# A change to a kernel

A Trainium2 kernel in raw Bass. Each change is traced through the code before it is run; then its result is given, and at the end why.

## The inputs

From the reference program:

~~~python
kernel_name = 'mk_perceiver_d1_seqx_r4_9c2898'
~~~

The reference program's inputs, by name, type and shape:

~~~text
x: float32 [16, 64, 1024]
ctx_4096: float32 [16, 1024, 1024]
L0_xattn_x1_scale: float32 [1]
L0_xattn_x1_zp: float32 [1]
L0_xattn_x2_scale: float32 [1]
L0_xattn_x2_zp: float32 [1]
L0_attn_Wqkv: float32 [1024, 1088]
L0_attn_Wo: float32 [1024, 1024]
L0_ffn_weight: float32 [1024, 1024]
L0_ffn_bias: float32 [1024]
L0_ffn_gate_w: float32 [8, 1024]
L0_ffn_in_channel_scale: float32 [8, 1024]
L0_ffn_out_channel_scale: float32 [8, 1024]
~~~

## The kernel

This version passes the check below. Parts that the changes do not touch are left out, as marked.

~~~python
from contextlib import ExitStack
import numpy as np
import concourse.bass as bass
from concourse import mybir
F32 = mybir.dt.float32
F16 = mybir.dt.float16
BF16 = mybir.dt.bfloat16
U8 = mybir.dt.uint8
FP8 = mybir.dt.float8e4
I16 = mybir.dt.int16
I32 = mybir.dt.int32
ALU = mybir.AluOpType
ACT = mybir.ActivationFunctionType
AX = mybir.AxisListType
P = 128
B, S, H = 16, 64, 1024
TILES = B * S // P
NH, D = 32, 32
NQKV = NH * D + 2 * D
KT = H // P
E = 8
HALF = 512
EPS = 1e-5
NEG_INF = -1e30
SCALE = float(D) ** -0.5
C_W, C_LN, C_ATT, C_XS = 256.0, 1024.0, 16.0, 16.0
ITEMS = 8
RING = 4
# ... lines 29 to 31 left out
UNITS = 66
# ... lines 33 to 40 left out
def wo_rows(wo):
    halves = wo.reshape(2, 2, 2, 2, 2, D, H).transpose(3, 0, 2, 1, 4, 5, 6)
    return halves.reshape(NH * D, H)
class Step:
# ... lines 45 to 50 stand in the diff
    def __init__(self, i):
        self.i = i
# ... lines 53 to 60 stand in the diff
        return (self.used + self.names.index(name)) % 2
# ... lines 62 to 67 left out
class Chain:
    def __init__(self, e, sem):
        self.e, self.sem, self.n = e, sem, 0
    def link(self, ins):
        ins.then_inc(self.sem, 1)
        self.n += 1
        self.e.wait_ge(self.sem, self.n)
# ... lines 75 to 79 left out
def at_least(e, sem, value):
    if value > 0:
        e.wait_ge(sem, value)
def build(nc, x, context, s1_in, z1_in, s2_in, z2_in, wqkv, wo, w_t, bias, gate_t, in_scale,
          out_scale, alibi, part_mask, pair_mask, out):
    ctx = ExitStack()
    with ctx:
        def sb(name, shape, dt):
            return ctx.enter_context(nc.sbuf_tensor(name, shape, dt))
# ... lines 89 to 96 stand in the diff
        insc = sb("insc", [4 * E, H], F16)
        outsc = sb("outsc", [4 * E, H], F16)
        ident = sb("ident", [P, P], F32)
        ident_h = sb("ident_h", [P, P], F16)
        mask_sb = sb("mask_sb", [4 * E, 2], F32)
# ... lines 102 to 108 stand in the diff
        (qR1, qR2, qZi, qF, qZ2s, qS12, qC, qKf, qT1, qT2) = (qpar[:, k:k + 1] for k in range(10))
        zi32 = sb("zi32", [P, 1], I32)
        ring = sb("ring", [P, RING, 2 * H], F32)
# ... lines 112 to 115 left out
        X = [sb(f"X{k}", [P, H], F32) for k in range(2)]
        XN = sb("XN", [P, H], F32)
        X2 = sb("X2", [P, H], F32)
        XL = sb("XL", [P, H], F32)
# ... lines 120 to 122 left out
        T16 = [sb(f"T16_{p}", [P, KT, P], F16) for p in ("hi", "lo")]
        ln2T = sb("ln2T", [P, KT, P], F32)
        attT = [sb(f"attT_{p}", [P, KT, P], F16) for p in ("hi", "lo")]
        k_sb = sb("k_sb", [P, P], F32)
        qT = [sb(f"qT_{p}", [P, 2, KT, S], F16) for p in ("hi", "lo")]
        kbd = [sb(f"kbd_{p}", [P, 2, 2 * S], F16) for p in ("hi", "lo")]
        vbd = [sb(f"vbd_{p}", [P, 2, UNITS], F16) for p in ("hi", "lo")]
        Pr = sb("Pr", [P, 2, NH // 2 * S], F32)
        PT = [sb(f"PT_{p}", [P, 2, HALF], F16) for p in ("hi", "lo")]
        tok = sb("tok", [P, H], F32)
# ... lines 133 to 139 stand in the diff
        rcp = sb("rcp", [P, 4, 2], F32)
        rt = sb("rt", [P, 4 * E], F32)
        rstack = sb("rstack", [P, 4, E], F16)
        rT = sb("rT", [4 * E, P], F16)
        C = ctx.enter_context(nc.psum_tensor("C", [P, 2, HALF], F32))
        T = ctx.enter_context(nc.psum_tensor("T", [P, 2, HALF], F32))
        R = ctx.enter_context(nc.psum_tensor("R", [P, 4, HALF], F32))
        s_quant = sem("s_quant")
        s_const = sem("s_const")
        s_alibi = sem("s_alibi")
        s_bias = sem("s_bias")
# ... lines 151 to 156 stand in the diff
        s_prep = sem("s_prep")
        s_prepa = sem("s_prepa")
        s_whi = sem("s_whi")
        s_wlo = sem("s_wlo")
# ... lines 161 to 163 left out
        s_rstd = [sem(f"s_rstd{k}") for k in range(3)]
# ... lines 165 to 171 left out
        s_t1hi = sem("s_t1hi")
# ... lines 173 to 210 left out
        s_free = [sem(f"s_free{k}") for k in range(2)]
# ... lines 212 to 216 left out
        ctx_v = context.rearrange("b (p k) n -> b p (k n)", k=KT)
# ... lines 218 to 227 stand in the diff
            e.tensor_tensor(rows, rows, mx[:, b, 8 * h:8 * h + 8].unsqueeze(2).broadcast_to([P, 8, S]),
                            ALU.subtract).then_inc(s_sub[b], 1)
        def attT_half(part, h):
            return attT[part][:, 4 * h:4 * h + 4, :].rearrange("p g (b t) -> p b g t", b=2)
        in_raw = X2[0:4 * E, :]
        out_raw = ln2T[0:4 * E, :, :].rearrange("p k t -> p (k t)")
        block = ctx.enter_context(nc.Block())
        @block.sync
        def _(e):
# ... lines 237 to 272 stand in the diff
        dq = 1.0 / (C_W * C_LN)
        @block.gpsimd
        def _(e):
            chain = Chain(e, s_pool)
            link = chain.link
            e.memset(rs[:, 3:4], 0.0).then_inc(s_warm, 1)
            e.memset(bfill[:, BRING * H // 2:], BASE_PAIR).then_inc(s_fill, 1)
# ... lines 280 to 283 left out
            for m in vbd:
# ... lines 285 to 299 stand in the diff
                high, low = (mask_sb[:, n:n + 1].broadcast_to([4 * E, H]) for n in range(2))
                link(e.tensor_tensor(raw, raw, sc[:, :], ALU.subtract))
                link(e.tensor_tensor(raw, raw, low, ALU.mult))
                link(e.tensor_tensor(sc[:, :], sc[:, :], high, ALU.mult))
                e.tensor_tensor(sc[:, :], sc[:, :], raw, ALU.add).then_inc(s_prep, 1)
            def first_half(s):
                if s.middle:
# ... lines 307 to 313 stand in the diff
                        e.wait_ge(s_fe, (s.i - 2) * 2 + n + 1)
                        if n == 0:
# ... lines 316 to 327 stand in the diff
                    e.wait_ge(s_xl2, s.i)
                    e.tensor_tensor(X2[:, :], X2[:, :], bias_sb[:, :], ALU.add).then_inc(s_x2b, 1)
                if s.next:
                    e.wait_ge(s_row, s.i + 2)
                    at_least(e, s_x2, s.i * 2)
# ... lines 333 to 340 stand in the diff
            def hi_part(dst, src, scale, done):
                e.activation(dst, src, ACT.Identity, scale=scale).then_inc(done, 1)
            def load_x(s):
                at_least(e, s_xc, s.i + 1)
                e.dma_start(XN[:, :], x_v[s.i + 1:s.i + 2].rearrange("o p h -> (o p) h"))\
                    .then_inc(s_x, 16)
            def conv(t, c):
                slot, use = c % RING, uses(t, c)
                e.wait_ge(s_ld[slot], (use + 1) * 16)
                before = (t - 1) * 4 + 4 if c < 2 else (t - 1) * 4 + c // 2 + 1
# ... lines 351 to 372 stand in the diff
                e.wait_ge(s_sub[b], m * 2 + h + 1)
                e.activation(Pr[:, b, cols], Pr[:, b, cols], ACT.Exp).then_inc(s_exp, 1)
# ... lines 375 to 385 left out
            def pt_hi(s, h, b):
                n = (s.i - 1) * 4 + 2 * h + b
                e.wait_ge(s_PT, n + 1)
                at_least(e, s_pv, n - 1)
                hi_part(PT[0][:, b, :], T[:, s.bank(f"PT{h}{b}"), :], 1.0, s_pthi)
            def ta_hi(s, h):
# ... lines 392 to 394 left out
                e.activation(attT_half(0, h), T[:, s.bank(f"Ta{h}"), :]
                             .rearrange("p (b g t) -> p b g t", b=2, t=S),
                             ACT.Identity, scale=C_ATT).then_inc(s_tahi, 1)
            def t1_hi(s, c):
                e.wait_ge(s_T1, s.i * 2 + c + 1)
# ... lines 400 to 406 stand in the diff
                e.activation(k_sb[:, :].rearrange("p (r d) -> p r d", r=4),
                             C[:, 0, 0:D].unsqueeze(1).broadcast_to([P, 4, D]), ACT.Identity,
                             scale=dq).then_inc(s_k, 1)
# ... lines 410 to 422 left out
            def q_hi(s, c):
                e.wait_ge(s_qT, s.i * 2 + c + 1)
                if c == 0:
                    at_least(e, s_sc, s.i * 2)
                hi_part(qT[0][:, :, 4 * c:4 * c + 4, :].rearrange("p b g t -> p b (g t)"),
# ... lines 428 to 433 stand in the diff
                                        T[:, s.bank("Tk"), 0:P].rearrange("p (b k) -> p b k", b=2),
                                        ACT.Identity, scale=pair_sb[:, j:j + 1])
                last.then_inc(s_khi, 1)
            def t0_copy(s):
                bank = s.bank("T0")
                e.wait_ge(s_T0, s.i + 2)
                at_least(e, s_ctx, s.i * 4 + 4)
                e.activation(aT[:, :, :].rearrange("p k t -> p (k t)"), T[:, bank, :].bitcast(F16),
                             ACT.Identity).then_inc(s_free[bank], 1)
            def router_exp(s):
                m = s.i - 1
                e.wait_ge(s_nmx, m + 1)
                e.activation(rt[:, E:2 * E], rt[:, 0:E], ACT.Exp, bias=rs[:, 0:1]).then_inc(s_rexp, 1)
            def rt_copy(s):
                m = s.i - 1
                e.wait_ge(s_rT, m + 1)
                at_least(e, s_os, m)
                hi_part(rT[:, :], T[0:4 * E, s.bank("rT"), :].bitcast(F16)[:, 0:P], 1.0,
                        s_free[s.bank("rT")])
            def xs_hi(s, c):
# ... lines 454 to 456 left out
                    e.wait_ge(s_qT, s.i * 2 + 2)
# ... lines 458 to 482 stand in the diff
                    conv(s.i, 6)
                if b:
                    outscale_copy(s)
                if m:
                    exp(s, 0, 0)
# ... lines 488 to 498 stand in the diff
                    exp(s, 1, 1)
                    pt_hi(s, 1, 0)
                    pt_hi(s, 1, 1)
                if f:
# ... lines 503 to 575 stand in the diff
                    xs_hi(s, 1)
            run_steps(first_half, second_half)
        @block.vector
        def _(e):
            chain = Chain(e, s_dve)
            link = chain.link
            def lo_part(dst, src, hi, scale, done):
                if scale == 1.0:
                    e.tensor_tensor(dst, src, hi, ALU.subtract).then_inc(done, 1)
                else:
                    e.scalar_tensor_tensor(dst, src, scale, hi, ALU.mult, ALU.subtract)\
                        .then_inc(done, 1)
            e.memset(bfill[:, 0:BRING * H // 2], BASE_PAIR).then_inc(s_fill, 1)
            e.wait_ge(s_quant, 4 * 16)
            link(e.reciprocal(qR2, qS2))
            link(e.tensor_scalar(qZ2s, qZ2, BASE, None, ALU.add))
            e.tensor_tensor(qS12, qS1, qS2, ALU.mult).then_inc(s_prep, 1)
# ... lines 593 to 602 left out
            link(e.tensor_copy(zfrac[:, 1, :], qT1.broadcast_to([P, S])))
# ... lines 604 to 621 stand in the diff
                for h in halves:
                    half_stats(k, src, h)
                e.sem_inc(s_step, 1)
# ... lines 625 to 631 stand in the diff
                t = s.i + 1
# ... lines 633 to 639 stand in the diff
                link(e.tensor_scalar(aq, tok[:, :], qR1, qZ1, ALU.mult, ALU.add))
# ... lines 641 to 646 left out
            def stats0(s):
                e.wait_ge(s_x, (s.i + 2) * 16)
                stats(0, XN)
            def x1(s):
# ... lines 651 to 653 left out
                e.scalar_tensor_tensor(src[:, :], C[:, :, :].rearrange("p a n -> p (a n)"), qS12,
                                       src[:, :], ALU.mult, ALU.add).then_inc(s_x1, 1)
                e.wait_ge(s_x1, s.i + 1)
                stats(1, src)
            def norm1(s):
                if s.back:
                    e.wait_ge(s_y, (s.i - 1) * 2)
                norm(1, s.i, X[s.i % 2], lambda ins: ins.then_inc(s_xl1, 1))
            def t1_lo(s, c):
                bank = s.bank(f"T1{c}")
# ... lines 664 to 670 stand in the diff
                    for h in range(2):
# ... lines 672 to 676 left out
            def q_lo(s, c):
                e.wait_ge(s_qhi, s.i * 2 + c + 1)
                hi, lo = (t[:, :, 4 * c:4 * c + 4, :].rearrange("p b g t -> p b (g t)") for t in qT)
                lo_part(lo, R[:, 2 + c, :].rearrange("p (b q) -> p b q", b=2), hi, dq, s_qlo)
            def k_lo(s):
# ... lines 682 to 689 left out
                last.then_inc(s_free[bank], 1)
            def scores_in(t, h, b):
                e.wait_ge(s_sc, t * 2 + b + 1)
                if t == 0:
                    e.wait_ge(s_alibi, 16)
                at_least(e, s_PT, t * 4)
                cols = slice(h * HALF, (h + 1) * HALF)
                e.scalar_tensor_tensor(Pr[:, b, cols], R[:, 2 * b + h, :], SCALE, alibi_sb[:, cols],
                                       ALU.mult, ALU.add).then_inc(s_stt, 1)
            def row_max(t, h, b):
                e.wait_ge(s_stt, t * 4 + 2 * h + b + 1)
                e.tensor_reduce(mx[:, b, 8 * h:8 * h + 8], Pr[:, b, h * HALF:(h + 1) * HALF]
                                .rearrange("p (g k) -> p g k", k=S), AX.X, ALU.max).then_inc(s_mx, 1)
# ... lines 703 to 748 left out
            def router_max(s):
                m, bank = s.i - 1, s.bank("rl")
                e.wait_ge(s_rl, m + 1)
                e.tensor_copy(rt[:, 0:E], T[:, bank, 0:E]).then_inc(s_free[bank], 1)
                e.wait_ge(s_free[bank], s.turn("rl") + 1)
                e.tensor_reduce(rs[:, 0:1], rt[:, 0:E], AX.X, ALU.max, negate=True).then_inc(s_nmx, 1)
# ... lines 755 to 765 left out
            def xs(s, c):
                m, bank, sl = s.i - 1, s.bank(f"is{c}"), slice(4 * c, 4 * c + 4)
                e.wait_ge(s_is, m * 2 + c + 1)
                rows = ln2T[:, sl, :].rearrange("p k t -> p (k t)")
                e.scalar_tensor_tensor(rows, T[:, bank, :], C_XS, rows, ALU.mult, ALU.mult)\
                    .then_inc(s_xs, 1)
            def xs_lo(s, c):
                m, bank, sl = s.i - 1, s.bank(f"is{c}"), slice(4 * c, 4 * c + 4)
                e.wait_ge(s_xshi, m * 2 + c + 1)
                lo_part(T16[1][:, sl, :], ln2T[:, sl, :], T16[0][:, sl, :], 1.0, s_free[bank])
            def result(s, n):
# ... lines 777 to 780 left out
                e.scalar_tensor_tensor(XL[:, cols], R[:, 2 + n, :], 1.0 / C_XS, XL[:, cols],
                                       ALU.mult, ALU.mult).then_inc(s_fe, 1)
            def first_half(s):
                f, m, b = s.front, s.middle, s.back
# ... lines 785 to 846 stand in the diff
                    v_lo(s)
# ... lines 848 to 867 stand in the diff
                if f:
# ... lines 869 to 883 left out
        def _(e):
# ... lines 885 to 909 left out
            def context(t, pair, s=None):
# ... lines 911 to 930 left out
                products(1, rows(1), False, pair == 3).then_inc(s_ctx, 1)
# ... lines 932 to 936 left out
            def t1(s):
                e.wait_ge(s_xl1, s.i + 1)
                for c in range(2):
                    transposes(s, f"T1{c}", [XL[:, k * P:(k + 1) * P] for k in range(4 * c, 4 * c + 4)],
                               s_T1)
            def kv(s, ks=range(KT)):
                if k_low(ks):
                    emptied(s, "T10")
                    emptied(s, "T11")
# ... lines 946 to 952 stand in the diff
                    last.then_inc(s_kv, 1)
            def query(s, n, ks=range(KT)):
                if n == 0 and k_low(ks):
                    at_least(e, s_an, s.i * 4)
                for k in ks:
                    rows = [t[:, k, :].rearrange("p (b t) -> p b t", b=2) for t in T16]
                    for g in range(4):
                        dst = R[:, 2 + n, :].rearrange("p (b g t) -> p g b t", b=2, t=S)[:, g]
# ... lines 961 to 969 left out
            def tk(s):
                e.wait_ge(s_k, s.i + 1)
                transposes(s, "Tk", [k_sb[:, :]], s_Tk)
# ... lines 973 to 1009 left out
            def ta(s, h):
                e.wait_ge(s_an, (s.i - 1) * 4 + 2 * h + 2)
                transposes(s, f"Ta{h}", [tok[:, b * HALF + n * P:b * HALF + (n + 1) * P]
                                         for b in range(2) for n in (2 * h, 2 * h + 1)], s_Ta)
            def project(s, n, ks):
# ... lines 1015 to 1018 left out
                if not k_low(ks) and n == 0:
# ... lines 1020 to 1026 stand in the diff
                if k == KT - 1:
                    last.then_inc(s_wo, 1)
            def t2(s):
                m = s.i - 1
                e.wait_ge(s_xl2, m + 1)
                for c in range(2):
                    transposes(s, f"T2{c}", [XL[:, k * P:(k + 1) * P] for k in range(4 * c, 4 * c + 4)],
                               s_T2)
# ... lines 1035 to 1042 left out
            def router_t(s):
                bank = bank_for(s, "rT")
                e.wait_ge(s_rst, s.i)
                e.transpose(T[0:4 * E, bank, :].bitcast(F16)[:, 0:P],
                            rstack[:, :, :].rearrange("p a e -> p (a e)"), ident_h[:, :])\
                    .then_inc(s_rT, 1)
# ... lines 1049 to 1059 left out
            def outscale(s, n):
                bank = s.last_bank(1 - n)
                e.wait_ge(s_free[bank], s.turns_before(bank))
# ... lines 1063 to 1068 left out
                if n == 1:
                    ins.then_inc(s_os, 1)
            def ffn(s, n, ks):
                for k in ks:
                    for part in range(2):
                        last = e.matmul(R[:, 2 + n, :], T16[part][:, k, :],
                                        sgn[:, k, n * HALF:(n + 1) * HALF],
# ... lines 1076 to 1083 stand in the diff
                    outscale(s, 0)
# ... lines 1085 to 1105 left out
                if m:
                    project(s, 0, low)
# ... lines 1108 to 1146 stand in the diff
                if n:
# ... lines 1148 to 1165 left out
    high = (np.arange(4 * E) // E % 2 == 0).astype(np.float32)
    arrays["part_mask"] = np.stack([high, 1 - high], axis=1)
    first = (np.arange(P) // D % 2 == 0).astype(np.float32)
# ... lines 1169 to 1177 left out
~~~

## The check

Each version is built for the chip and then run in the instruction-level simulator with its race detector on. The run must end, and the outputs must be finite and agree with the reference within bounds. A version can fail by a data race, a semaphore race, a deadlock, NaN or inf, wrong values, a read of memory that it has not written, or a refusal by the build. The simulator fills memory that was never written with NaN and refuses most reads of bytes that still belong to an earlier tile.

## Change 1, to the kernel above

~~~diff
--- before.py
+++ after.py
@@ -45,6 +45,13 @@
     T_ORDER = [("M", "PT00"), ("M", "PT01"), ("M", "PT10"), ("M", "PT11"), ("M", "Ta0"), ("M", "Ta1"),
                ("F", "T10"), ("F", "T11"), ("M", "T20"), ("M", "T21"), ("F", "Tk"), ("M", "rl"),
                ("N", "T0"), ("M", "rT"), ("M", "is0"), ("M", "is1")]
+    T_ORDER_1 = [("M", "PT00"), ("M", "PT01"), ("M", "PT10"), ("M", "PT11"), ("F", "T10"), ("F", "T11"),
+                 ("M", "Ta0"), ("M", "Ta1"), ("F", "Tk"), ("N", "T0"), ("M", "T20"), ("M", "T21"),
+                 ("M", "rl"), ("M", "rT"), ("M", "is0"), ("M", "is1")]
+    T_ORDER_0 = [("F", "T10"), ("F", "T11"), ("N", "T0"), ("F", "Tk")]
+    @classmethod
+    def order(cls, i):
+        return {0: cls.T_ORDER_0, 1: cls.T_ORDER_1}.get(i, cls.T_ORDER)
     @staticmethod
     def stages(i):
         return {"N": i + 1 < TILES, "F": 0 <= i < TILES, "M": 1 <= i <= TILES}
@@ -53,8 +60,8 @@
         has = self.stages(i)
         self.next, self.front, self.middle = has["N"], has["F"], has["M"]
         self.back = i >= 2
-        self.names = [n for r, n in self.T_ORDER if has[r]]
-        self.used = sum(self.stages(k)[r] for k in range(-1, i) for r, _ in self.T_ORDER)
+        self.names = [n for r, n in self.order(i) if has[r]]
+        self.used = sum(self.stages(k)[r] for k in range(-1, i) for r, _ in self.order(k))
     def is_step(self, *steps):
         return self.i in steps
     def bank(self, name):
@@ -89,8 +96,12 @@
         def sem(name):
             return ctx.enter_context(nc.semaphore(name))
         Wqkv = [sb(f"Wqkv_{p}", [P, KT, NQKV], F16) for p in ("hi", "lo")]
-        Wo = [sb(f"Wo_{p}", [P, KT, H], F16) for p in ("hi", "lo")]
+        Wo_hl = sb("Wo", [P, 2, KT, H], F16)
+        Wo = [Wo_hl[:, p] for p in range(2)]
         sgn = sb("sgn", [P, KT, H], FP8)
+        under_wo = Wo_hl[:, :, :, :].rearrange("p a k n -> p (a k n)").bitcast(F32)
+        under_sgn = sgn[:, :, :].rearrange("p k n -> p (k n)").bitcast(F32)
+        wqkv_raw = [under_wo[:, k * NQKV:(k + 1) * NQKV] for k in range(KT - 1)] + [under_sgn[:, 0:NQKV]]
         alibi_sb = sb("alibi_sb", [P, NH // 2 * S], F32)
         bias_sb = sb("bias_sb", [P, H], F32)
         gate_sb = sb("gate_sb", [P, KT, E], F32)
@@ -102,7 +113,7 @@
         pair_sb = sb("pair_sb", [P, 2], F32)
         zfrac = sb("zfrac", [P, 3, S], BF16)
         zflag = sb("zflag", [P, 1], I32)
-        consts = sb("consts", [P, 4], F32)
+        consts = sb("consts", [P, 2], F32)
         quant = sb("quant", [P, 4], F32)
         (qS1, qZ1, qS2, qZ2) = (quant[:, k:k + 1] for k in range(4))
         qpar = sb("qpar", [P, 10], F32)
@@ -133,7 +144,7 @@
         st = [sb(f"st{k}", [P, 2, 6], F32) for k in range(3)]
         small = sb("small", [P, 21], F32)
         mv = [small[:, 2 * k:2 * k + 2] for k in range(3)]
-        rstd = [small[:, 6 + 3 * k:9 + 3 * k] for k in range(3)]
+        rstd = [small[:, 6 + 2 * k:8 + 2 * k] for k in range(3)]
         rowsum = small[:, 15:17]
         rs = small[:, 17:21]
         mx = sb("mx", [P, 2, 16], F32)
@@ -151,6 +162,7 @@
         s_warm = sem("s_warm")
         s_ld = [sem(f"s_ld{k}") for k in range(RING)]
         s_rf = [sem(f"s_rf{k}") for k in range(RING)]
+        s_lw = [sem(f"s_lw{k}") for k in range(KT)]
         s_x = sem("s_x")
         s_out = sem("s_out")
         s_init = sem("s_init")
@@ -218,10 +230,12 @@
         wqkv_v = wqkv.rearrange("(k p) n -> p k n", p=P)
         wo_v = wo.rearrange("(k p) n -> p k n", p=P)
         wt_v = w_t.rearrange("(k p) n -> p k n", p=P)
-        pieces = {0: [("qkv", k) for k in range(KT)],
-                  1: [("wo", k) for k in range(KT // 2)] + [("ffn", k) for k in range(KT // 2)]}
         def uses(t, c):
-            return t * 2 + c // RING + (0, 2, 4)[min(t, 2)]
+            return t * 2 + c // RING + (2 if t > 1 else 0)
+        def weight_uses(kind):
+            return uses(1, ITEMS - 1) + {"wo": 1, "ffn": 2}[kind]
+        def weight_piece(k):
+            return ring[:, k, :].rearrange("p (k n) -> p k n", k=2)
         def subtract_max(e, t, h, b):
             rows = Pr[:, b, h * HALF:(h + 1) * HALF].rearrange("p (g k) -> p g k", k=S)
             e.wait_ge(s_mx, t * 4 + 2 * h + b + 1)
@@ -237,36 +251,38 @@
             def load_piece(slot, use, dst, src):
                 at_least(e, s_rf[slot], use)
                 e.dma_start(dst, src).then_inc(s_ld[slot], 16)
-            e.dma_start(quant[:, 0:1], s1_in.rearrange("(o c) -> o c", o=1).broadcast_to([P, 1]))\
-                .then_inc(s_quant, 16)
-            e.dma_start(quant[:, 1:2], z1_in.rearrange("(o c) -> o c", o=1).broadcast_to([P, 1]))\
-                .then_inc(s_quant, 16)
-            e.dma_start(quant[:, 2:3], s2_in.rearrange("(o c) -> o c", o=1).broadcast_to([P, 1]))\
-                .then_inc(s_quant, 16)
-            e.dma_start(quant[:, 3:4], z2_in.rearrange("(o c) -> o c", o=1).broadcast_to([P, 1]))\
-                .then_inc(s_quant, 16)
+            def load_context(t, first, count):
+                for c in range(first, first + count):
+                    pair, b = divmod(c, 2)
+                    src = ctx_v[t * 2 + b:t * 2 + b + 1, :, pair * 2 * H:(pair + 1) * 2 * H]
+                    load_piece(c % RING, uses(t, c), ring[:, c % RING, :],
+                               src.rearrange("o p n -> (o p) n"))
+            def load_constants():
+                for dst, src in ((mask_sb[:, :], part_mask), (pair_sb[:, :], pair_mask),
+                                 (gate_sb[:, :, :], gate_t.rearrange("(k p) e -> p k e", p=P))):
+                    e.dma_start(dst, src).then_inc(s_const, 16)
+                for dst, src in ((in_raw, in_scale), (out_raw, out_scale)):
+                    for k in range(4):
+                        e.dma_start(dst[k * E:(k + 1) * E, :], src).then_inc(s_const, 16)
             def first_half(s):
                 if not s.front:
                     return
+                load_context(s.i, 0, 4)
+                if s.is_step(0):
+                    load_constants()
                 if s.is_step(1):
+                    e.dma_start(alibi_sb[:, :], alibi).then_inc(s_alibi, 16)
+                load_context(s.i, 4, 4)
+                if s.is_step(0):
+                    for k in range(KT):
+                        e.dma_start(wqkv_raw[k], wqkv_v[:, k, :]).then_inc(s_lw[k], 16)
+                if s.is_step(1):
+                    for k in range(KT // 2):
+                        load_piece(k, weight_uses("wo"), weight_piece(k), wo_v[:, 2 * k:2 * k + 2, :])
+                    for k in range(KT // 2):
+                        load_piece(k, weight_uses("ffn"), weight_piece(k), wt_v[:, 2 * k:2 * k + 2, :])
                     e.dma_start(bias_sb[:, :], bias.rearrange("(o n) -> o n", o=1)
                                 .broadcast_to([P, H])).then_inc(s_bias, 16)
-                for c in range(ITEMS):
-                    pair, b = divmod(c, 2)
-                    src = ctx_v[s.i * 2 + b:s.i * 2 + b + 1, :, pair * 2 * H:(pair + 1) * 2 * H]
-                    load_piece(c % RING, uses(s.i, c), ring[:, c % RING, :],
-                               src.rearrange("o p n -> (o p) n"))
-                if s.is_step(*pieces):
-                    for n, (kind, k) in enumerate(pieces[s.i]):
-                        slot = n % RING
-                        if kind == "qkv":
-                            dst, src = ring[:, slot, 0:NQKV], wqkv_v[:, k, :]
-                        else:
-                            dst = ring[:, slot, :].rearrange("p (k n) -> p k n", k=2)
-                            src = (wo_v if kind == "wo" else wt_v)[:, 2 * k:2 * k + 2, :]
-                        load_piece(slot, uses(s.i, ITEMS - 1) + 1 + n // RING, dst, src)
-                if s.is_step(0):
-                    e.dma_start(alibi_sb[:, :], alibi).then_inc(s_alibi, 16)
             run_steps(first_half, lambda s: None)
             e.wait_ge(s_out, 16 * TILES)
         SMALL_CONST = 16 * (3 + 8)
@@ -285,15 +301,14 @@
                 link(e.memset(m[:, :, :], 0.0))
             for h in range(2):
                 link(e.memset(vbd[0][h * S:(h + 1) * S, :, 2 * D + h:2 * D + h + 1], 1.0))
-            for k, value in enumerate((-0.5, EPS, 1.0, C_LN)):
+            for k, value in enumerate((-0.5, EPS)):
                 link(e.memset(consts[:, k:k + 1], value))
             e.nop().then_inc(s_init, 1)
-            def inv_std(k, t, factor):
+            def inv_std(k, t):
                 e.wait_ge(s_st[k], t + 1)
                 link(e.tensor_tensor(rstd[k][:, 0:1], mv[k][:, 1:2], consts[:, 1:2], ALU.add))
-                link(e.tensor_tensor(rstd[k][:, 1:2], rstd[k][:, 0:1], consts[:, 0:1], ALU.pow))
-                e.tensor_tensor(rstd[k][:, 2:3], rstd[k][:, 1:2], consts[:, factor:factor + 1],
-                                ALU.mult).then_inc(s_rstd[k], 1)
+                e.tensor_tensor(rstd[k][:, 1:2], rstd[k][:, 0:1], consts[:, 0:1], ALU.pow)\
+                    .then_inc(s_rstd[k], 1)
             def prepare_scales(k):
                 raw, sc = ((in_raw, insc), (out_raw, outsc))[k]
                 e.wait_ge(s_prepa, k + 1)
@@ -307,7 +322,7 @@
                     subtract_max(e, s.i - 1, 0, 1)
                     subtract_max(e, s.i - 1, 1, 1)
                 if s.is_step(1):
-                    prepare_scales(1)
+                    inv_std(1, s.i)
                 for n in range(2):
                     if s.back:
                         cols = slice(n * HALF, (n + 1) * HALF)
@@ -316,12 +331,12 @@
                             e.wait_ge(s_x2b, s.i - 1)
                         e.tensor_tensor(X2[:, cols], X2[:, cols], XL[:, cols], ALU.add).then_inc(s_y, 1)
             def second_half(s):
-                if s.front:
-                    inv_std(1, s.i, 3)
+                if s.front and not s.is_step(1):
+                    inv_std(1, s.i)
                 if s.next:
-                    inv_std(0, s.i + 1, 2)
+                    inv_std(0, s.i + 1)
                 if s.middle:
-                    inv_std(2, s.i - 1, 2)
+                    inv_std(2, s.i - 1)
                 if s.middle:
                     if s.is_step(1):
                         e.wait_ge(s_bias, 16)
@@ -333,8 +348,9 @@
                     e.tensor_tensor(X[(s.i + 1) % 2][:, :], XN[:, :],
                                     rowsum[:, 1:2].broadcast_to([P, H]), ALU.add)\
                         .then_inc(s_xc, 1)
-                if s.is_step(0):
+                if s.is_step(-1):
                     prepare_scales(0)
+                    prepare_scales(1)
             run_steps(first_half, second_half)
         @block.scalar
         def _(e):
@@ -351,22 +367,20 @@
                 at_least(e, s_ctx, before if c < BRING else t * 4 + 1)
                 e.activation(b8[:, c % BRING, :], ring[:, slot, :], ACT.Identity, scale=qR2,
                              bias=qZ2).then_inc(s_rf[slot], 1)
-            def weights(s, wanted, first=0, count=KT):
-                for n, (kind, k) in enumerate(pieces[s.i]):
-                    slot = n % RING
-                    if kind != wanted or not first <= k < first + count:
-                        continue
-                    e.wait_ge(s_ld[slot], (uses(s.i, ITEMS - 1) + 2 + n // RING) * 16)
-                    if kind == "qkv":
-                        dst, src, f, sc = Wqkv[0][:, k, :], ring[:, slot, 0:NQKV], ACT.Identity, C_W
-                    else:
-                        src = ring[:, slot, :].rearrange("p (k n) -> p k n", k=2)
-                        dst = (Wo[0] if kind == "wo" else sgn)[:, 2 * k:2 * k + 2, :]
-                        f, sc = (ACT.Identity, C_W) if kind == "wo" else (ACT.Sign, 1.0)
-                    if kind == "ffn":
-                        e.activation(dst, src, f, scale=sc, saturate=False).then_inc(s_rf[slot], 1)
-                    else:
-                        e.activation(dst, src, f, scale=sc).then_inc(s_whi, 1)
+            def wqkv_hi(first, count):
+                for k in range(first, first + count):
+                    e.wait_ge(s_lw[k], 16)
+                    e.activation(Wqkv[0][:, k, :], wqkv_raw[k], ACT.Identity, scale=C_W).then_inc(s_whi, 1)
+            def wo_hi(k):
+                e.wait_ge(s_ld[k], (weight_uses("wo") + 1) * 16)
+                if k == 0:
+                    e.wait_ge(s_wlo, KT)
+                e.activation(Wo[0][:, 2 * k:2 * k + 2, :], weight_piece(k), ACT.Identity, scale=C_W)\
+                    .then_inc(s_whi, 1)
+            def sign(k):
+                e.wait_ge(s_ld[k], (weight_uses("ffn") + 1) * 16)
+                e.activation(sgn[:, 2 * k:2 * k + 2, :], weight_piece(k), ACT.Sign, scale=1.0,
+                             saturate=False).then_inc(s_rf[k], 1)
             def exp(s, h, b):
                 m = s.i - 1
                 cols = slice(h * HALF, (h + 1) * HALF)
@@ -400,7 +414,7 @@
                 if c == 0:
                     at_least(e, s_ffn, (s.i - 1) * 2)
                 hi_part(T16[0][:, 4 * c:4 * c + 4, :].rearrange("p k t -> p (k t)"),
-                        T[:, s.bank(f"T1{c}"), :], 1.0, s_t1hi)
+                        T[:, s.bank(f"T1{c}"), :], C_LN, s_t1hi)
             def kv_copy(s):
                 e.wait_ge(s_kv, s.i + 1)
                 at_least(e, s_Tk, s.i)
@@ -428,6 +442,8 @@
                         R[:, 2 + c, :].rearrange("p (b q) -> p b q", b=2), dq, s_qhi)
             def k_hi(s):
                 e.wait_ge(s_Tk, s.i + 1)
+                if s.is_step(0):
+                    e.wait_ge(s_const, SMALL_CONST)
                 at_least(e, s_sc, s.i * 2)
                 for j in range(2):
                     last = e.activation(kbd[0][:, :, j * S:(j + 1) * S],
@@ -458,25 +474,20 @@
                 if c == 0 and not s.front:
                     e.wait_ge(s_ffn, m * 2)
                 hi_part(T16[0][:, 4 * c:4 * c + 4, :], ln2T[:, 4 * c:4 * c + 4, :], 1.0, s_xshi)
-            def prepare_scales():
-                e.wait_ge(s_const, SMALL_CONST)
-                e.activation(insc[:, :], in_raw, ACT.Identity).then_inc(s_prepa, 1)
-                e.activation(outsc[:, :], out_raw, ACT.Identity).then_inc(s_prepa, 1)
+            for n, scalar in enumerate((s1_in, z1_in, s2_in, z2_in)):
+                e.dma_start(quant[:, n:n + 1], scalar.rearrange("(o c) -> o c", o=1).broadcast_to([P, 1]))\
+                    .then_inc(s_quant, 16)
             load_x(Step(-1))
             e.wait_ge(s_warm, 1)
             e.wait_ge(s_fill, 2)
             e.activation(rs[:, 2:3], rs[:, 3:4], ACT.Identity)
             e.wait_ge(s_prep, 1)
-            def load_constants():
-                for dst, src in ((mask_sb[:, :], part_mask), (pair_sb[:, :], pair_mask),
-                                 (gate_sb[:, :, :], gate_t.rearrange("(k p) e -> p k e", p=P))):
-                    e.dma_start(dst, src).then_inc(s_const, 16)
-                for dst, src in ((in_raw, in_scale), (out_raw, out_scale)):
-                    for k in range(4):
-                        e.dma_start(dst[k * E:(k + 1) * E, :], src).then_inc(s_const, 16)
             def first_half(s):
                 f, m, b = s.front, s.middle, s.back
-                if s.is_step(1, 2):
+                if s.is_step(1):
+                    conv(s.i, 6)
+                    conv(s.i, 7)
+                elif s.is_step(2):
                     conv(s.i, 4)
                     conv(s.i, 5)
                 elif f:
@@ -488,11 +499,73 @@
                     exp(s, 0, 1)
                     pt_hi(s, 0, 0)
                     pt_hi(s, 0, 1)
-                if s.is_step(1, 2):
+                if s.is_step(2):
                     conv(s.i, 6)
+            def entry():
+                s = Step(-1)
+                conv(s.i + 1, 0)
+                conv(s.i + 1, 1)
+                conv(s.i + 1, 2)
+                t0_copy(s)
+                conv(s.i + 1, 3)
+                conv(s.i + 1, 4)
+                conv(s.i + 1, 5)
+            def second_half_0(s):
+                load_x(s)
+                conv(s.i, 7)
+                wqkv_hi(0, 3)
+                t1_hi(s, 0)
+                t1_hi(s, 1)
+                wqkv_hi(3, 5)
+                for c in range(4):
+                    conv(s.i + 1, c)
+                kv_copy(s)
+                q_hi(s, 0)
+                q_hi(s, 1)
+                k_hi(s)
+                t0_copy(s)
+                conv(s.i + 1, 4)
+                conv(s.i + 1, 5)
+            def second_half_1(s):
+                load_x(s)
+                exp(s, 1, 0)
+                exp(s, 1, 1)
+                pt_hi(s, 1, 0)
+                pt_hi(s, 1, 1)
+                t1_hi(s, 0)
+                t1_hi(s, 1)
+                wo_hi(0)
+                kv_copy(s)
+                ta_hi(s, 0)
+                ta_hi(s, 1)
+                wo_hi(1)
+                wo_hi(2)
+                q_hi(s, 0)
+                k_hi(s)
+                wo_hi(3)
+                q_hi(s, 1)
+                for k in range(4):
+                    sign(k)
+                t0_copy(s)
+                conv(s.i + 1, 0)
+                t2_copy(s, 0)
+                t2_copy(s, 1)
+                conv(s.i + 1, 1)
+                router_exp(s)
+                conv(s.i + 1, 2)
+                rt_copy(s)
+                conv(s.i + 1, 3)
+                xs_hi(s, 0)
+                xs_hi(s, 1)
             def second_half(s):
+                if s.is_step(-1):
+                    return entry()
+                if s.is_step(0):
+                    return second_half_0(s)
+                if s.is_step(1):
+                    return second_half_1(s)
                 f, m, b, n = s.front, s.middle, s.back, s.next
-                if n and not s.is_step(-1):
+                if n:
                     load_x(s)
                 if m:
                     exp(s, 1, 0)
@@ -503,73 +576,38 @@
                     conv(s.i, 7)
                 if m:
                     ta_hi(s, 0)
-                if s.is_step(1):
-                    weights(s, "wo")
-                if m:
                     ta_hi(s, 1)
-                if s.is_step(1):
-                    weights(s, "ffn", 0, 2)
                 if b:
                     store(s)
-                late = s.is_step(1)
-                usual = n and not s.is_step(0, 1)
-                if usual:
+                if n:
                     conv(s.i + 1, 0)
                     conv(s.i + 1, 1)
-                if s.is_step(0):
-                    weights(s, "qkv", 0, 5)
                 if f:
                     t1_hi(s, 0)
                     t1_hi(s, 1)
-                if usual and f:
+                if n:
                     conv(s.i + 1, 2)
-                if s.is_step(0):
-                    weights(s, "qkv", 5)
-                    prepare_scales()
-                    conv(s.i + 1, 0)
-                    conv(s.i + 1, 1)
                 if f:
                     kv_copy(s)
-                if late:
-                    weights(s, "ffn", 2, 2)
-                if s.is_step(-1):
-                    conv(s.i + 1, 2)
-                if usual and f:
+                if n:
                     conv(s.i + 1, 3)
                 if f:
                     q_hi(s, 0)
-                if s.is_step(0):
-                    q_hi(s, 1)
                 if m:
                     t2_copy(s, 0)
                     t2_copy(s, 1)
                 if f:
                     k_hi(s)
-                if usual and f:
+                if n:
                     conv(s.i + 1, 4)
-                if late:
-                    conv(s.i + 1, 0)
-                    conv(s.i + 1, 1)
                 if m:
                     router_exp(s)
                 if n:
                     t0_copy(s)
-                if usual and f:
                     conv(s.i + 1, 5)
-                if late:
-                    conv(s.i + 1, 2)
-                if s.is_step(-1):
-                    conv(s.i + 1, 3)
-                    load_constants()
-                    conv(s.i + 1, 4)
-                    conv(s.i + 1, 5)
-                if s.is_step(0):
-                    conv(s.i + 1, 2)
-                if s.is_step(0, 1):
-                    conv(s.i + 1, 3)
                 if m:
                     rt_copy(s)
-                if f and m:
+                if f:
                     q_hi(s, 1)
                 if m:
                     xs_hi(s, 0)
@@ -604,18 +642,19 @@
             link(e.tensor_tensor(qT2, qT1, zfrac[:, 1, 0:1], ALU.subtract))
             e.tensor_copy(zfrac[:, 2, :], qT2.broadcast_to([P, S])).then_inc(s_prep, 1)
             e.wait_ge(s_prep, 2)
-            def weights(s, first=0, count=KT):
-                for n, (kind, k) in enumerate(pieces[s.i]):
-                    slot = n % RING
-                    if kind == "ffn" or not first <= k < first + count:
-                        continue
-                    e.wait_ge(s_whi, {0: 0, 1: KT}[s.i] + n + 1)
-                    if kind == "qkv":
-                        hi, lo, src = Wqkv[0][:, k, :], Wqkv[1][:, k, :], ring[:, slot, 0:NQKV]
-                    else:
-                        hi, lo = (w[:, 2 * k:2 * k + 2, :] for w in Wo)
-                        src = ring[:, slot, :].rearrange("p (k n) -> p k n", k=2)
-                    lo_part(lo, src, hi, C_W, s_rf[slot])
+            def wqkv_lo(first, count):
+                for k in range(first, first + count):
+                    e.wait_ge(s_whi, k + 1)
+                    lo_part(Wqkv[1][:, k, :], wqkv_raw[k], Wqkv[0][:, k, :], C_W, s_wlo)
+            def wo_lo(first, count):
+                for k in range(first, first + count):
+                    e.wait_ge(s_whi, KT + k + 1)
+                    hi, lo = (w[:, 2 * k:2 * k + 2, :] for w in Wo)
+                    lo_part(lo, weight_piece(k), hi, C_W, s_rf[k])
+            def prepare_scales():
+                e.wait_ge(s_const, SMALL_CONST)
+                e.tensor_copy(insc[:, :], in_raw).then_inc(s_prepa, 1)
+                e.tensor_copy(outsc[:, :], out_raw).then_inc(s_prepa, 1)
             def half_stats(k, src, h):
                 link(e.bn_stats(st[k][:, h, :], src[:, h * HALF:(h + 1) * HALF]))
             def stats(k, src, halves=(0, 1)):
@@ -625,7 +664,7 @@
                 e.bn_aggr(mv[k][:, :], st[k][:, :, :].rearrange("p a s -> p (a s)")).then_inc(s_st[k], 1)
             def norm(k, t, src, ins_done):
                 e.wait_ge(s_rstd[k], t + 1)
-                ins = e.tensor_scalar(XL[:, :], src[:, :], mv[k][:, 0:1], rstd[k][:, 2:3],
+                ins = e.tensor_scalar(XL[:, :], src[:, :], mv[k][:, 0:1], rstd[k][:, 1:2],
                                       ALU.subtract, ALU.mult)
                 ins_done(ins)
             def norm0(s, between=lambda: None):
@@ -633,7 +672,7 @@
                 if s.middle:
                     e.wait_ge(s_Ta, s.i * 2)
                 e.wait_ge(s_rstd[0], t + 1)
-                link(e.tensor_scalar(tok[:, :], XN[:, :], mv[0][:, 0:1], rstd[0][:, 2:3],
+                link(e.tensor_scalar(tok[:, :], XN[:, :], mv[0][:, 0:1], rstd[0][:, 1:2],
                                      ALU.subtract, ALU.mult))
                 between()
                 at_least(e, s_T0, t)
@@ -664,7 +703,7 @@
                 e.wait_ge(s_t1hi, s.i * 2 + c + 1)
                 sl = slice(4 * c, 4 * c + 4)
                 lo_part(T16[1][:, sl, :].rearrange("p k t -> p (k t)"), T[:, bank, :],
-                        T16[0][:, sl, :].rearrange("p k t -> p (k t)"), 1.0, s_free[bank])
+                        T16[0][:, sl, :].rearrange("p k t -> p (k t)"), C_LN, s_free[bank])
             def v_lo(s):
                 e.wait_ge(s_vhi, s.i + 1)
                 for b in range(2):
@@ -785,62 +824,100 @@
                 if m:
                     scores_in(s.i - 1, 1, 0)
                     row_max(s.i - 1, 0, 1)
-                if m:
                     scores_in(s.i - 1, 1, 1)
                     row_max(s.i - 1, 1, 0)
                     subtract_max(e, s.i - 1, 1, 0)
                     row_max(s.i - 1, 1, 1)
+                if s.is_step(1):
+                    x1(s)
                 if m:
                     pt_lo(s, 0, 0)
                     pt_lo(s, 0, 1)
                 if b:
                     result(s, 0)
+                if s.is_step(1):
+                    norm1(s)
                 if m:
                     attn_rows(s, 0, 0)
                     attn_rows(s, 0, 1)
-                if m:
                     pt_lo(s, 1, 0)
                     pt_lo(s, 1, 1)
                 if b:
                     result(s, 1)
-                if m:
+                if s.is_step(1):
+                    t1_lo(s, 0)
+                    t1_lo(s, 1)
+                elif m:
                     ta_lo(s, 0)
+                if m:
                     attn_rows(s, 1, 0)
                     attn_rows(s, 1, 1)
+            def entry(s):
+                stats0(s)
+                norm0(s)
+                prepare_scales()
+            def second_half_0(s):
+                x1(s)
+                norm1(s)
+                wqkv_lo(0, 2)
+                t1_lo(s, 0)
+                t1_lo(s, 1)
+                wqkv_lo(2, 6)
+                stats0(s)
+                norm0(s)
+                v_lo(s)
+                q_lo(s, 0)
+                q_lo(s, 1)
+                k_lo(s)
+                scores_in(s.i, 0, 0)
+                scores_in(s.i, 0, 1)
+                row_max(s.i, 0, 0)
+                subtract_max(e, s.i, 0, 0)
+            def second_half_1(s):
+                v_lo(s)
+                ta_lo(s, 0)
+                ta_lo(s, 1)
+                wo_lo(0, 2)
+                q_lo(s, 0)
+                k_lo(s)
+                wo_lo(2, 2)
+                q_lo(s, 1)
+                stats0(s)
+                norm0(s)
+                x2(s, 0)
+                x2(s, 1)
+                norm2(s)
+                scores_in(s.i, 0, 0)
+                scores_in(s.i, 0, 1)
+                router_max(s)
+                router_probs(s)
+                row_max(s.i, 0, 0)
+                subtract_max(e, s.i, 0, 0)
+                xs(s, 0)
+                xs(s, 1)
+                xs_lo(s, 0)
+                xs_lo(s, 1)
             def second_half(s):
                 f, m, n = s.front, s.middle, s.next
                 if s.is_step(-1):
-                    stats0(s)
-                    norm0(s)
+                    return entry(s)
                 if s.is_step(0):
-                    weights(s, 0, 1)
+                    return second_half_0(s)
                 if s.is_step(1):
-                    weights(s, 0, 2)
+                    return second_half_1(s)
                 if f:
                     x1(s)
-                if s.is_step(0):
-                    weights(s, 1, 1)
-                if s.is_step(1):
-                    weights(s, 2, 1)
                 if m:
                     ta_lo(s, 1)
                 if f:
                     norm1(s)
-                if s.is_step(0):
-                    weights(s, 2, 2)
-                if s.is_step(1):
-                    weights(s, 3, 1)
-                if n and not s.is_step(-1, 0):
+                if n:
                     stats0(s)
                 if m:
                     x2(s, 0)
                 if f:
                     t1_lo(s, 0)
                     t1_lo(s, 1)
-                if s.is_step(0):
-                    weights(s, 4, 4)
-                    stats0(s)
-                    norm0(s)
                 if m:
                     x2(s, 1)
                 if f:
@@ -848,20 +925,17 @@
                 def second_norm():
                     if m:
                         norm2(s)
-                if n and not s.is_step(-1, 0):
+                if n:
                     norm0(s, second_norm)
                 else:
                     second_norm()
                 if f:
                     q_lo(s, 0)
-                if s.is_step(0):
-                    q_lo(s, 1)
-                if f:
                     k_lo(s)
                 if m:
                     router_max(s)
                     router_probs(s)
-                if f and m:
+                if f:
                     q_lo(s, 1)
                 if m:
                     xs(s, 0)
@@ -946,7 +1020,7 @@
                     e.wait_ge(s_x1, s.i + 1)
                 for k in ks:
                     if s.is_step(0):
-                        e.wait_ge(s_rf[k % RING], 3 + k // RING)
+                        e.wait_ge(s_wlo, k + 1)
                     last = split_product(C[:, 0, 0:2 * D], [t[:, k, :] for t in T16],
                                          [w[:, k, H:NQKV] for w in Wqkv], k == 0, k == KT - 1)
                 if ks[-1] == KT - 1:
@@ -1020,7 +1094,7 @@
                     emptied(s, "Ta1")
                 for k in ks:
                     if s.is_step(1) and n == 0:
-                        e.wait_ge(s_rf[k // 2], 7)
+                        e.wait_ge(s_rf[k // 2], weight_uses("wo") + 1)
                     last = split_product(R[:, n, :], [t[:, k, :] for t in attT],
                                          [w[:, k, n * HALF:(n + 1) * HALF] for w in Wo],
                                          k == 0, k == KT - 1)
@@ -1076,8 +1150,22 @@
                                         start=k == 0 and part == 0, stop=k == KT - 1 and part == 1)
                 if k == KT - 1:
                     last.then_inc(s_ffn, 1)
+            def first_half_1(s):
+                context(s.i, 2)
+                pt(s, 0, 0)
+                pt(s, 0, 1)
+                context(s.i, 3)
+                pv(s, 0, 0)
+                pv(s, 0, 1)
+                pt(s, 1, 0)
+                pt(s, 1, 1)
+                t1(s)
+                pv(s, 1, 0)
+                pv(s, 1, 1)
             def first_half(s):
                 f, m, b = s.front, s.middle, s.back
+                if s.is_step(1):
+                    return first_half_1(s)
                 if f:
                     context(s.i, 2)
                 if b:
@@ -1108,39 +1196,75 @@
                     ta(s, 1)
                     project(s, 1, low)
                     project(s, 0, high)
+            def entry(s):
+                t0(s)
+                context(s.i + 1, 0, s)
+                context(s.i + 1, 1)
+            def second_half_0(s):
+                t1(s)
+                for k in range(KT):
+                    kv(s, [k])
+                    query(s, 0, [k])
+                    query(s, 1, [k])
+                t0(s)
+                tk(s)
+                context(s.i + 1, 0, s)
+                context(s.i + 1, 1)
+                scores(s, 0)
+                scores(s, 1)
+            def second_half_1(s):
+                kv(s)
+                ta(s, 0)
+                query(s, 0)
+                ta(s, 1)
+                tk(s)
+                query(s, 1)
+                t0(s)
+                project(s, 0, low)
+                project(s, 1, low)
+                project(s, 0, high)
+                project(s, 1, high)
+                context(s.i + 1, 0, s)
+                t2(s)
+                scores(s, 0)
+                scores(s, 1)
+                router(s)
+                context(s.i + 1, 1)
+                router_t(s)
+                inscale(s, 0)
+                inscale(s, 1)
             def second_half(s):
                 f, m, n = s.front, s.middle, s.next
+                if s.is_step(-1):
+                    return entry(s)
+                if s.is_step(0):
+                    return second_half_0(s)
+                if s.is_step(1):
+                    return second_half_1(s)
                 if f:
                     t1(s)
                 if m:
                     project(s, 1, high)
-                if s.is_step(0):
-                    for k in range(KT):
-                        kv(s, [k])
-                        query(s, 0, [k])
-                        query(s, 1, [k])
-                elif f:
+                if f:
                     kv(s)
                     query(s, 0)
                 if m:
                     t2(s)
-                if f and m:
+                if f:
                     query(s, 1, low[:1])
-                if f:
                     tk(s)
-                if f and m:
                     query(s, 1, low[1:])
                 if m:
                     router(s)
                 if n:
                     t0(s)
-                if f and m:
+                if f:
                     query(s, 1, high[:2])
                 if n:
                     context(s.i + 1, 0, s)
                 if m:
                     router_t(s)
-                if f and m:
+                if f:
                     query(s, 1, high[2:])
                 if m:
                     inscale(s, 0)
~~~

### Trace

1. Hunks in order.
- Step: `T_ORDER_1`, `T_ORDER_0` and `order(i)` set the T bank rotation per step.
- Buffers: `Wo` becomes two views of `Wo_hl`. `wqkv_raw` lies under `Wo_hl` and `sgn`. `consts` shrinks to 2 columns and `rstd` to 2 each.
- Semaphores: eight `s_lw`. `uses` and `weight_uses` renumber the ring.
- sync: alibi moves to step 1, wqkv bypasses the ring, and constants load from here.
- gpsimd: the factor is dropped, `inv_std(1)` of step 1 moves to the first half, and both scale preparations move to step -1.
- scalar: `wqkv_hi`, `wo_hi`, `sign`; `C_LN` in `t1_hi`; quant DMAs; `entry`, `second_half_0`, `second_half_1`.
- vector: `wqkv_lo`, `wo_lo`, `prepare_scales`; `C_LN` in `t1_lo`; step 1 gets `x1`, `norm1`, `t1_lo` in its first half.
- tensor: waits on `s_wlo` and `weight_uses`; own lists for steps -1, 0, 1.

2. Do the aliases fit? NQKV = 1024 + 64 = 1088. `Wo_hl` has 2*8*1024*2 = 32768 bytes, which is 8192 F32, and seven slices take 7616. `sgn` has 8192 bytes, which is 2048 F32, and needs 1088. Overwriting needs both readers done: `wo_hi(0)` has `e.wait_ge(s_wlo, KT)`, and each `wqkv_lo` follows its `wqkv_hi` through `s_whi`. `sign` comes later on the same queue. This closes.

3. Does the arithmetic survive? The third `rstd` column times 1.0 or `C_LN` is gone. Norms 0 and 2 used 1.0. Norm 1's factor returns as scale `C_LN` in both `t1_hi` and `t1_lo`, so high plus low still give `C_LN*x`. `rstd` for k=2 ends at column 12, below `rowsum` at 15. Values agree.

4. Ring counts. `uses`: tile 0 gives 0,1; tile 1 gives 2,3; wo is 3+1 = 4; ffn is 5; tile 2 gives 4+2 = 6,7. Each use has one `s_rf` increment: conv, `wo_lo` (fifth), `sign` (sixth), conv(2,c) (seventh for c<4). `project` waits for 5, which `wo_lo` supplies. Loads wait for the use number, so the increments are serial.

5. Constants. DVE waits for `SMALL_CONST` = 176 before the copies, and gpsimd waits on `s_prepa` for each. `k_hi` of step 0 gains its own wait for `pair_sb`. Alibi is issued after tile 1's first four loads, which need `s_rf` at 2, i.e. conv(0,4) to conv(0,7). ACT does conv(0,7) before anything that waits for scores, so no cycle comes from there.

6. Bank order. Step -1 uses one turn, step 0 starts at 1 and step 1 at 5. PE in step 0: T10, T11, T0, Tk, as in `T_ORDER_0`. PE in step 1: PT00, PT01, PT10, PT11, T10, T11, Ta0, Ta1, Tk, T0, T20, T21, rl, rT, is0, is1, as in `T_ORDER_1`. The counts 4 and 16 match the old ones.

7. Step 0 by hand. ACT: load_x, conv(0,7), wqkv_hi 0-2, t1_hi, wqkv_hi 3-7, conv(1,0..3), kv_copy, q_hi, k_hi, t0_copy, conv(1,4), conv(1,5). DVE: x1, norm1, wqkv_lo 0-1, t1_lo, wqkv_lo 2-7, stats0, norm0, v_lo, q_lo, k_lo, scores. PE: t1, kv and query per k, t0, tk, context(1,0), context(1,1), scores. `conv(1,0)` needs `s_ctx` at 4, supplied by PE's first half. `context(1,0)` needs conv(1,0) and conv(1,1), which ACT passed before kv_copy, and aT, which t0_copy gives. PE's t0 needs DVE's norm0, which needs only gpsimd's `inv_std(0, 1)`. Step 0 drains.

8. Step 1, first half. ACT: conv(1,6), conv(1,7) (`s_ctx` at 5, met), exp, pt_hi. DVE's x1 needs context(1,3), which PE runs after PT00 and PT01; those need exps, DVE's scores_in calls, which stand before x1, and banks already freed. PE's t1 wants PT10 and PT11 freed; DVE does pt_lo(1,0) and pt_lo(1,1) after attn_rows(0,*), and pv(0,*) stands before that on PE. It moves.

9. Step 1, second half, up to t0. `wo_hi(0)` needs `s_ld[0]` at 80, whose load needs `s_rf[0]` at 4 (conv(1,4), done). kv, ta and tk are met by kv_copy, ta_hi, ta_lo, and query by attn_rows. DVE's `wo_lo(2,2)` needs `wo_hi(3)`, before q_hi(1). `sign(k)` needs the ffn load, which needs `wo_lo` of that slot: available. PE's t0 follows norm0 on DVE; ACT's t0_copy follows. The four `project` calls need `wo_lo` and ta_lo, both earlier. PE arrives at `context(s.i + 1, 0, s)`.

10. Can PE pass context(2,0)? Its items come from `pair, b = divmod(c, 2)`: c = 0 and c = 1. Eight items are covered by four calls per tile (`s_ctx` counts four per tile), two items per call. So it consumes conv(2,0) and conv(2,1). ACT's list reads `t0_copy(s)`, `conv(s.i + 1, 0)`, `t2_copy(s, 0)`, `t2_copy(s, 1)`, `conv(s.i + 1, 1)`. Conv(2,1) therefore stands behind both t2 copies. PE's list reads `context(s.i + 1, 0, s)`, then `t2(s)`. The transposes that the copies read are issued only after the context call.

11. Could some other increment release either side? Slot 1's `s_rf` is at 6 after `sign(1)`; the seventh is conv(2,1) itself. The T2 transposes have one producer, `t2`. The bodies of `context` and `t2_copy` with their waits are left out, but `t2_copy` fills `ln2T` from T20 and T21, and it cannot do so before `t2`. The Trainium skill's PSUM page says ScalarE's queue is strict FIFO and matmuls run in program order (only LDWEIGHTS is pulled ahead), so neither queue can step around its blocked head. The cycle is: PE context(2,0) waits for ACT conv(2,1), which waits behind t2_copy, which waits for PE t2, which is behind context(2,0).

12. Is this peculiar to step 1? In the steady list ACT runs conv(s.i+1,0) and conv(s.i+1,1) before t1_hi, and PE has t2 before context. In the removed code `late` had t2_copy before the convs, with t2 before context too. Only the new pair of lists crosses them.

13. Weighing. No race, aliasing or value fault appeared before this point, and the build has no visible reason to refuse. The crossed order in step 1 is met on every schedule. The forecast is a hang in step 1's second half, with PE stuck at context(2,0), ACT at t2_copy, and the others behind them. The remaining doubt is the unseen body of `context`.

Verdict before the run: it deadlocks (chance of passing: 5 in 100).

### Result

The version deadlocked.

~~~text
DeadlockException: Deadlock detected!
simulate(): machine quiescent with 15 timeline(s) still parked — deadlock:
  Core 0: ACT waits for PE, PE waits for ACT.
  The program has branches, so an instruction said to be still to come may never run.
  Core 0: ACT is stuck at I-629 (EventSemaphore, just before kernel.py:358): s_T2 (Sem169) is 0 and must be >= 1. PE I-3582 (Matmult, kernel.py:1009) would add 1, but comes 38 instructions after I-3541, where PE is stuck; 15 more instructions would add to it.
  Core 0: PE is stuck at I-3541 (Matmult, kernel.py:994): s_rf1 (Sem110) is 6 and must be >= 7. ACT I-635 (Activation, kernel.py:368) would add 1, but comes 4 instructions after I-629, where ACT is stuck; 11 more instructions would add to it.
  Core 0: SP is stuck at I-128 (DMACopy, kernel.py:253): s_rf1 (Sem110) is 6 and must be >= 7. ACT I-635 (Activation, kernel.py:368) would add 1, but comes 4 instructions after
~~~

## Trying a fix

Step 11 found this cycle: ACT I-629 waits for `s_T2`, PE I-3541 for `s_rf1` at 7. The SP entry is cut. The same slip follows: PE's `context(s.i + 1, 1)` precedes `router_t`, but ACT has `rt_copy` before `conv(s.i + 1, 3)`. Both conversions must move ahead.

~~~diff
--- before.py
+++ after.py
@@ -549,11 +549,11 @@
                 t0_copy(s)
                 conv(s.i + 1, 0)
+                conv(s.i + 1, 1)
                 t2_copy(s, 0)
                 t2_copy(s, 1)
-                conv(s.i + 1, 1)
                 router_exp(s)
                 conv(s.i + 1, 2)
+                conv(s.i + 1, 3)
                 rt_copy(s)
-                conv(s.i + 1, 3)
                 xs_hi(s, 0)
                 xs_hi(s, 1)
~~~

Both context calls now find their two conversions ahead of any ACT wait on later PE work. The moved conversions need only ring loads, released by the four `sign` calls, and `s_ctx` counts of at most 8, reached in the first half. No count or bank turn changes. A race hidden by the hang remains possible, for instance over `ln2T`, where `out_raw` lies, or in left-out waits; a pass is the likelier outcome. Chance of passing: 86 in 100.

The patched version passed the check.

The pass confirms that this order drains; the second move was not tested alone, and the patched version was not run on a chip. That `context(s.i + 1, 1)` waits for conv(2,3) is read from the call and its item numbers, since the body of `context` is left out. The patch cures the fault. It gives up having both t2 copies ahead of conv(2,1), and `rt_copy` ahead of conv(2,3). "Both conversions must move ahead" is too strong: PE's `second_half_1` could instead issue `t2` before `context(s.i + 1, 0, s)` and `router_t` before `context(s.i + 1, 1)`.

## Why change 1 failed

The deciding rule comes from code and message: a wait never ends when every increment that could still meet it sits behind an instruction of another queue that waits, in turn, for something behind the first wait. It holds for both crossings, t2 and rT.

Before the change PE ran `t2` ahead of the context call, and ACT ran conv(2,3) ahead of `rt_copy`, so neither crossing existed.

A chip would hang too (not run). The Trainium skill's PSUM page gives ScalarE a strict FIFO and matmuls program order.

The trace in hindsight. The forecast was right, and by the real cause: steps 10 and 11 decided it. They did not look further down the lists, where `rt_copy` and `context(s.i + 1, 1)` cross in the same way; the first hang hid that pair.

Step 7 is false in "needs only gpsimd's `inv_std(0, 1)`": in step 0 `norm0` also has `at_least(e, s_T0, t)` with t = 1, and `stats0` before it waits for `s_x` at 32. The `s_T0` count of 1 comes from step -1, so the conclusion stands.

Steps 10, 11 and 13 rested on the left-out bodies of `context` and `t2_copy`. The result settles that doubt: the first waits on `s_rf1`, the second on `s_T2`. Step 8's "(`s_ctx` at 5, met)" depends on `BRING`, whose value is not printed, but both branches, 4 and 5, are met.

Step 9 names the wrong suppliers for kv and ta. `kv` waits for `s_x1` and for the emptied banks of T10 and T11, which DVE's `x1` and `t1_lo` give. `ta` waits for `s_an`, which by its place belongs to `attn_rows` (body left out). All three stand in DVE's first half, so PE still arrives at the context call.

To carry over. When per-engine instruction lists are rewritten by hand, pair each wait with its supplier in the other list and check that no cycle of engines forms in which each one waits ahead of the instruction that the next one needs. Here ACT had `t2_copy` ahead of conv(2,1), and PE had context(2,0) ahead of `t2`. Turning the order round on either engine breaks the cycle. After finding one crossing, read both lists to the end for the next.
